# A change to a kernel

A Trainium2 kernel in raw Bass. Each change is traced through the code before it is run; then its result is given, and at the end why.

## The inputs

From the reference program:

~~~python
kernel_name = 'mk_audio_tower_d1_tok_audfeat768_r4_c40f69'
~~~

The reference program's inputs, by name, type and shape:

~~~text
x: float32 [64, 256, 192]
L0_tok_Wq: float32 [8, 16]
L0_tok_bq: float32 [8]
L0_tok_Wkv: float32 [16, 16]
L0_tok_bkv: float32 [8]
L0_attn_Wq: float32 [192, 768]
L0_attn_Wk: float32 [192, 192]
L0_attn_Wv: float32 [192, 192]
L0_attn_Wo: float32 [768, 192]
L0_ffn_in_weight: float32 [768, 192]
L0_ffn_in_bias: float32 [768]
L0_ffn_out_weight: float32 [768, 192]
~~~

## The kernel

This version passes the check below. Parts that the changes do not touch are left out, as marked.

~~~python
from contextlib import ExitStack
import numpy as np
import concourse.bass as bass
from concourse import mybir
ALU = mybir.AluOpType
ACT = mybir.ActivationFunctionType
F32 = mybir.dt.float32
F32R = mybir.dt.float32r
BF16 = mybir.dt.bfloat16
AX_X = mybir.AxisListType.X
P = 128
D = 192
D2 = D - P
DP = 2 * P
T = 16
T2 = T // 2
NH, NKV, HD = 12, 3, 64
REP = NH // NKV
DQ, DKV = NH * HD, NKV * HD
NW = DQ + 2 * P + DKV
V_COLS = slice(NW - DP, NW)
V_OF = DP - DKV
PROJ = (3, 0, 1, 2)
HID = 768
NM = HID // P
SCALE = float(np.float32((HD * 4 / 12) ** -0.5))
TOK_SCALE = float(np.float32(1.0) / np.sqrt(np.float32(D)))
EPS = 1e-5
HEADS = (0, 4, 1, 5, 2, 6, 3, 7, 8, 10, 9, 11)
SLOT = {h: h if h < 8 else (8, 9, 10, 11)[h - 8] for h in range(NH)}
SCORE_ORDER = (8, 4, 9, 5, 0, 6, 1, 7, 2, 10, 3, 11)
BANK_ENDS = (7, 3, 11)
GROUPS = (1, 0, 2)
B32 = 32
NB = P // B32
PIECES = ((0, 8), (8, 4))
NEG = -1e30
HEAD_ROWS = [16 * r + i + 32 * u for r in range(2) for u in range(2) for i in range(16)]
GELU_ORDER = (4, 5, 0, 1, 2, 3)
SWAP = [(i + 16) % 32 for i in range(32)]
# ... lines 41 to 46 left out
    blk = (token[:, None] // T2 == row[None, :] // T2)
    def lanes(low, high, factor):
        rows = (np.concatenate([low, high], 1)[token] * np.float32(factor)).astype(np.float32).T[HEAD_ROWS]
        return np.concatenate([rows, rows], 0)
# ... lines 51 to 57 left out
def program(nc, x, w_tok, b_tok, bq_row, w_att1, w_att2, wo, w_in1, w_in2, b_in, w_out,
            c_ident, c_rope_kc, c_rope_ks, c_rope_qc, c_rope_qs, c_mask, c_blk, out):
    NSEQ = x.shape[0]
    NP = NSEQ // 2
    with ExitStack() as ctx:
        def sb(name, shape, dt=F32):
            return ctx.enter_context(nc.sbuf_tensor(name, shape, dt))
        def sem(name):
            return ctx.enter_context(nc.semaphore(name))
        RING = [ctx.enter_context(nc.psum_tensor(f"ring{a}", [P, 1536], F32)) for a in range(2)]
        B6 = ctx.enter_context(nc.psum_tensor("bank6", [P, 512], F32))
        B7 = ctx.enter_context(nc.psum_tensor("bank7", [P, 512], F32))
        TOK_QK, TOK_REST = RING[1][:, 0:512], RING[1][:, 512:512 + DP]
        TOK_VQ = (B7[:, 0:2 * D], RING[1][:, 1024:1024 + 2 * D])
        TOK_S, TOK_AT, TOK_H = RING[1][:, 512 + DP:1024], B7[:, 0:DP], RING[0][:, 512:512 + 2 * D]
        HIDDEN = (RING[0][:, 1024:1536], B6[:], RING[1][:, 512:1024])
        ATT_Y, ATT_Y0 = RING[1][:, 1024:1024 + D], B6[:, 0:D]
        LAST_T, LAST_Y = (B7[:], RING[1][:, 0:512], B7[:]), B7[:, 0:D]
        FFN_Y, FFN_Y_END = B6[:, 0:2 * D], RING[0][:, 512:512 + 2 * D]
        FIRST_T = (B6[:], B7[:], RING[0][:, 1024:1536])
        V_MM = RING[0][:, 1024:1536].rearrange("p (a c) -> p a c", a=2)
        ident = sb("ident", [P, P])
        rope_kc, rope_ks, rope_qc, rope_qs = (sb(n, [P, P]) for n in ("rope_kc", "rope_ks", "rope_qc", "rope_qs"))
        smask, blk = sb("smask", [P, P]), sb("blk", [P, P // 2])
        half_neg, warm = sb("half_neg", [P, 2]), sb("warm", [P, 2])
        still = sb("still", [P, 2 * D])
        wrep = sb("wrep", [P, 3, T2])
        bd_qk, bd_vqv = sb("bd_qk", [P, P]), sb("bd_vqv", [P, 3, P // 2])
        bqk_row, bias_rows = sb("bqk_row", [P, DP]), sb("bias_rows", [P, 2])
        bias_sc = sb("bias_sc", [P, 1])
        w_raw1, w_raw2 = sb("w_raw1", [P, NW]), sb("w_raw2", [P, NW])
        WH1, WL1, W2S = (sb(n, [P, NW], F32R) for n in ("WH1", "WL1", "W2S"))
# ... lines 90 to 92 left out
        b_hid, wout_sb = sb("b_hid", [P, NM]), sb("wout_sb", [P, NM, D])
# ... lines 94 to 101 left out
        st1, mv1, ve1, rs1 = sb("st1", [P, 2, 6]), sb("mv1", [P, 2, 2]), sb("ve1", [P, 2]), sb("rs1", [P, 2])
        xn = sb("xn", [P, 2, DP])
        XH, XL = sb("XH", [P, 2, 2, P], F32R), sb("XL", [P, 2, 2, P], F32R)
        rot_c, rot_s, qkT = (sb(n, [P, 4, 2, 2, P]) for n in ("rot_c", "rot_s", "qkT"))
        m_neg, e_sum, e_rcp = (sb(n, [P, 2, NH]) for n in ("m_neg", "e_sum", "e_rcp"))
        E, EB, ET = (sb(n, [P, 2, NH * P]) for n in ("E", "EB", "ET"))
        v_tok, v_late, OT = sb("v_tok", [P, 2, DKV]), sb("v_late", [P, DKV]), sb("OT", [P, 2, DQ])
        h2, h2_kept = sb("h2", [P, 2, D]), sb("h2_kept", [P, 2, D])
        st2, mv2, ve2, rs2 = sb("st2", [P, 2, 6]), sb("mv2", [P, 2, 2]), sb("ve2", [P, 2]), sb("rs2", [P, 2])
        hn, off2 = sb("hn", [P, 2, DP]), sb("off2", [P, 1])
        HH, HL = sb("HH", [P, 2, 2, P], F32R), sb("HL", [P, 2, 2, P], F32R)
        G, out_sb = sb("G", [P, NM, 2 * P]), sb("out_sb", [P, 2, D])
        s_const, s_w1, s_w2, s_w3 = sem("s_const"), sem("s_w1"), sem("s_w2"), sem("s_w3")
        s_scaled, s_bd, s_hi, s_lo, s_zero, s_warm = (
            sem(n) for n in ("s_scaled", "s_bd", "s_hi", "s_lo", "s_zero", "s_warm"))
        s_warm_exp, s_padded, s_still, s_low = sem("s_warm_exp"), sem("s_padded"), sem("s_still"), sem("s_low")
        pool_passed, dve_passed = sem("pool_passed"), sem("dve_passed")
        x_loaded = sem("x_loaded")
        qkT_mm, s_mm, aT_mm, h_mm = (sem(n) for n in ("qkT_mm", "s_mm", "aT_mm", "h_mm"))
        vq_mm = sem("vq_mm")
        tqk_out, s_masked, s_max = (sem(n) for n in ("tqk_out", "s_masked", "s_max"))
        t_exp, t_rcp, t_norm = sem("t_exp"), sem("t_rcp"), sem("t_norm")
        aT_out, vq_out, h_out = sem("aT_out"), sem("vq_out"), sem("h_out")
        ln1_st, ln1_mv, ln1_ve, ln1_rs, xn_out = (
            sem(n) for n in ("ln1_st", "ln1_mv", "ln1_ve", "ln1_rs", "xn_out"))
# ... lines 127 to 139 left out
        y_mm, h2_out, h2_copied = sem("y_mm"), sem("h2_out"), sem("h2_copied")
# ... lines 141 to 145 left out
        gelu_out = sem("gelu_out")
        ffn_mm, res_out, stored = sem("ffn_mm"), sem("res_out"), sem("stored")
        x_dram = x.rearrange("s (i r) d -> s r i d", i=2)
        spill = nc.dram_tensor("spill", (2, P, NH * P), F32, kind="Internal").ap()
        block = ctx.enter_context(nc.Block())
        def need(eng, s, value):
            if not isinstance(value, int) or value > 0:
                eng.wait_ge(s, value)
        def wait_apart(eng, passed, *waits):
            for s, v in waits:
                need(eng, s, v)
            eng.sem_inc(passed, 1)
        def run(eng, step):
            step(-1, False, True, False, False)
            step(0, True, True, False, False)
            step(1, True, True, True, False)
            with eng.Fori(2, NP - 1) as p:
                step(p, True, True, True, True)
            step(NP - 1, True, False, True, True)
            step(NP, False, False, True, True)
            step(NP + 1, False, False, False, True)
        @block.sync
        def _(sp):
            def load(n):
                for a in range(2):
                    rows = x_dram[bass.ds(2 * n + a, 1)].rearrange("o r i d -> (o r) i d")
                    sp.dma_start(x_sb[:, :, a, :], rows).then_inc(x_loaded, 16)
                    sp.dma_start(x2_sb[:, :, a * D2:(a + 1) * D2], rows[:, :, P:D]).then_inc(x_loaded, 16)
            def blocks_moved(a, q):
                for k, (s0, heads) in enumerate(PIECES):
                    c = slice(s0 * P, (s0 + heads) * P)
                    sp.wait_ge(blocks_out, 6 * q + 3 * a + 2 + k)
                    need(sp, filled[k], 64 * (2 * (q - 1) + a + 1))
                    sp.dma_start(spill[a, :, c], EB[:, a, c]).then_inc(spilled[k], 16)
                for k, (s0, heads) in enumerate(PIECES):
                    c = slice(s0 * P, (s0 + heads) * P)
                    need(sp, pv_mm, 4 * (q - 1) + 2 * a + k + 1)
                    sp.wait_ge(spilled[k], 16 * (2 * q + a + 1))
                    for j in range(NB):
                        sp.dma_start(ET[j * B32:(j + 1) * B32, a, c].rearrange("r (i e) -> r i e", i=NB),
                                     spill[a, :, c].rearrange("(i r) (j e) -> j r i e", i=NB, j=NB)[j]
                                     ).then_inc(filled[k], 16)
            def load_ahead(n):
                sp.wait_ge(s_mm, n)
                load(n)
            def store(n):
                sp.wait_ge(res_out, n + 1)
                for k in range(2):
                    sp.dma_start(out[bass.ds(2 * n, 2), k * D2:(k + 1) * D2].rearrange("a r d -> r a d"),
                                 out_sb[(1 - k) * D2:(2 - k) * D2]).then_inc(stored, 16)
            def step(p, att, ffn, fin, more):
                if ffn and not (isinstance(p, int) and p == NP):
                    blocks_moved(1, p - 1)
                if more:
                    load_ahead(p + 2)
                if isinstance(p, int) and p == 0:
                    for k in range(2):
                        sp.sem_inc(spilled[k], 16)
                        sp.sem_inc(filled[k], 64)
                elif att:
                    blocks_moved(0, p)
                if fin:
                    store(p - 2)
            load(0)
            for dst, src in ((smask, c_mask), (ident, c_ident), (rope_kc, c_rope_kc), (rope_ks, c_rope_ks),
                             (rope_qc, c_rope_qc), (rope_qs, c_rope_qs)):
                sp.dma_start(dst[:], src).then_inc(s_const, 16)
            step(-1, False, False, False, True)
            step(0, True, False, False, True)
            step(1, True, True, False, True)
            with sp.Fori(2, NP - 2) as p:
                step(p, True, True, True, True)
            step(NP - 2, True, True, True, False)
            step(NP - 1, True, True, True, False)
            step(NP, False, True, True, False)
            step(NP + 1, False, False, True, False)
            sp.wait_ge(stored, 32 * NP)
        @block.scalar
        def _(act):
            for dst, src in ((wrep[:].rearrange("p j s -> p (j s)"), w_tok), (blk[:], c_blk), (bias_rows[:], b_tok),
                             (bqk_row[:, 0:P], bq_row)):
                act.dma_start(dst, src).then_inc(s_w1, 16)
            act.wait_ge(s_zero, 1)
            act.wait_ge(s_warm_exp, 1)
            nc.scalar.activation(warm[:, 1:2], half_neg[:, 0:1], ACT.Exp).then_inc(s_warm_exp, 1)
            act.wait_ge(x_loaded, 64)
            for dst, src in ((w_raw1, w_att1), (w_raw2, w_att2)):
                act.dma_start(dst[:], src).then_inc(s_w2, 16)
            for dst, src in ((win_raw[:, 0:HID], w_in1), (win_raw[:, HID:2 * HID], w_in2), (b_hid[:], b_in),
                             (wo_sb[:], wo.rearrange("(m r) d -> r m d", r=P)),
                             (wout_sb[:], w_out.rearrange("(m r) d -> r m d", r=P))):
                act.dma_start(dst, src).then_inc(s_w3, 16)
            def step(p, att, tok, ffn, fin):
                n = p + 1
                att_first = isinstance(p, int) and p == 0
                def score_exp(a, k):
                    g = GROUPS[k]
                    act.wait_ge(max_out, 6 * p + 3 * a + k + 1)
                    for s in range(REP * g, REP * (g + 1)):
                        last = nc.scalar.activation(E[:, a, s * P:(s + 1) * P], RING[a][:, s * P:(s + 1) * P], ACT.Exp,
                                                    bias=m_neg[:, a, s:s + 1], accum_out=e_sum[:, a, s:s + 1])
                    last.then_inc(exp_out, 1)
                def heads_out(q):
                    for b, c in enumerate((slice(0, 512), slice(512, DQ))):
                        heads = (c.stop - c.start) // P
                        act.wait_ge(pv_mm, 4 * q + b + 1)
                        nc.scalar.copy(OT[:, 0, c].rearrange("p (h i c) -> p h i c", h=heads, i=NB),
                                       RING[0][:, c].rearrange("p (i h c) -> p h i c", h=heads, i=NB)).then_inc(OT_out, 1)
                def tok_vq(i):
                    act.wait_ge(vq_mm, 2 * n + i + 1)
                    for k, (dst, bias) in enumerate(((t_v, bias_rows[:, 1:2]), (t_q, bias_sc[:]))):
                        r0 = (i ^ k) * (P // 2)
                        rows = slice(r0, r0 + P // 2)
                        nc.scalar.activation(dst[rows], TOK_VQ[i][rows].rearrange("p (a d) -> p a d", a=2),
                                             ACT.Identity, bias=bias[rows]).then_inc(vq_out, 1)
                def first_copied(k):
                    g = GROUPS[k]
                    s0, heads = PIECES[g // 2]
                    h0 = REP * g - s0
                    act.wait_ge(first_mm, k + 1)
                    nc.scalar.copy(
                        ET[:, 0, s0 * P:(s0 + heads) * P].rearrange("p (i h c) -> p h i c", i=NB, h=heads)[:, h0:h0 + REP],
                        FIRST_T[k].rearrange("p (h i c) -> p h i c", h=REP, i=NB)).then_inc(first_out, 1)
                if att and not att_first:
                    act.wait_ge(s_warm_exp, p + 1)
                    nc.scalar.activation(warm[:, 1:2], half_neg[:, 0:1], ACT.Exp).then_inc(s_warm_exp, 1)
                if ffn:
                    act.wait_ge(ln2_off, p)
                    need(act, hT_mm, p - 1)
                    nc.scalar.activation(hn[:, 0, 0:D], h2[:, 0, :], ACT.Identity, scale=rs2[:, 0:1], bias=off2[:])
                    nc.scalar.activation(hn[:, 0, D:DP], h2[:, 0, P:D], ACT.Identity, scale=rs2[:, 0:1],
                                         bias=off2[:]).then_inc(hn_out[0], 1)
                if att:
                    act.wait_ge(h_out, p + 1)
                    need(act, h2_out, 2 * p - 1)
                    nc.scalar.copy(h_cur[0][:], h_next[:, 0, :]).then_inc(h_kept[0], 1)
                    nc.scalar.copy(h_wait[:], h_next[:, 1, :]).then_inc(h_moved, 1)
                if tok:
                    if isinstance(p, int) and p == -1:
                        act.wait_ge(s_scaled, 4)
                    tok_vq(0)
                    tok_vq(1)
                    if isinstance(p, int) and p == -1:
                        act.wait_ge(s_w2, 16 * 2)
                        nc.scalar.copy(WH1[:], w_raw1[:]).then_inc(s_hi, 1)
                    act.wait_ge(s_max, n + 1)
                    for a in range(2):
                        nc.scalar.activation(t_e[:, a, :], t_s[:, a, :], ACT.Exp, bias=t_neg[:, a:a + 1],
# ... lines 294 to 300 left out
                if tok:
                    act.wait_ge(aT_mm, n + 1)
                    nc.scalar.copy(t_aT[:].rearrange("p a c -> p (a c)"), TOK_AT).then_inc(aT_out, 1)
                if att_first:
# ... lines 305 to 310 left out
                if att:
                    act.wait_ge(v_out, p + 1)
                    need(act, pv_mm, 4 * p)
                    nc.scalar.copy(v_late[:], v_tok[:, 1]).then_inc(v_kept, 1)
                    act.wait_ge(h_moved, p + 1)
                    need(act, h2_out, 2 * p)
                    nc.scalar.copy(h_cur[1][:], h_wait[:]).then_inc(h_kept[1], 1)
                if ffn:
                    act.wait_ge(hT_mm, p)
                    nc.scalar.copy(HH[:].rearrange("p c a t -> p (c a t)"), B7[:]).then_inc(HH_out, 1)
                if att_first:
# ... lines 322 to 328 left out
                if tok:
                    act.wait_ge(xT_mm, n + 1)
                    nc.scalar.copy(XH[:].rearrange("p c a t -> p (c a t)"), B7[:]).then_inc(XH_out, 1)
                    if isinstance(p, int) and p == -1:
                        act.wait_ge(s_w3, 16 * 5)
                        nc.scalar.copy(FH1[:], win_raw[:, 0:HID]).then_inc(s_hi, 1)
                        nc.scalar.copy(F2S[:], win_raw[:, HID:2 * HID]).then_inc(s_hi, 1)
                if att_first:
                    score_exp(1, 1)
                    score_exp(1, 2)
                if ffn:
                    act.wait_ge(s_warm, p)
                    nc.scalar.activation(warm[:, 0:1], warm[:, 0:1], ACT.Gelu).then_inc(s_warm, 1)
                    for m in GELU_ORDER if att else range(NM):
                        act.wait_ge(hid_mm, 3 * (p - 1) + m // 2 + 1)
                        nc.scalar.activation(G[:, m, :], HIDDEN[m // 2][:, (m % 2) * DP:(m % 2 + 1) * DP], ACT.Gelu,
                                             bias=b_hid[:, m:m + 1]).then_inc(gelu_out, 1)
            run(act, step)
        @block.gpsimd
        def _(pool):
            nc.gpsimd.memset(half_neg[:], -0.5).then_inc(s_zero, 1)
            nc.gpsimd.memset(warm[:, 0:1], 0.0).then_inc(s_warm, 1)
            nc.gpsimd.memset(warm[:, 1:2], 0.0).then_inc(s_warm_exp, 1)
            nc.gpsimd.memset(still[:], 0.0).then_inc(s_still, 1)
            def step(p, att, tok, ffn, fin):
                n = p + 1
                def rstd2(done, a):
                    wait_apart(pool, pool_passed, (ln2_mv, done))
                    nc.gpsimd.tensor_scalar(ve2[:, a:a + 1], mv2[:, a, 1:2], EPS, None, ALU.add).then_inc(ln2_ve, 1)
                    pool.wait_ge(ln2_ve, done)
                    nc.gpsimd.tensor_tensor(rs2[:, a:a + 1], ve2[:, a:a + 1], half_neg[:, 0:1],
                                            ALU.pow).then_inc(ln2_rs, 1)
                    if a == 0:
                        wait_apart(pool, pool_passed, (ln2_rs, done))
                        nc.gpsimd.tensor_scalar(off2[:], mv2[:, a, 0:1], rs2[:, a:a + 1], -1.0,
                                                ALU.mult, ALU.mult).then_inc(ln2_off, 1)
                def rotated(a, i, done):
                    b = PROJ[i]
                    pool.wait_ge(rot_out, 4 * p + i + 1)
                    sin = (rope_ks if b == 3 else rope_qs)[:].rearrange("p (o t) -> p o t", o=1).broadcast_to([P, 2, P])
                    nc.gpsimd.tensor_tensor(rot_s[:, b, :, a], rot_s[:, b, :, a], sin, ALU.mult).then_inc(sin_out, 1)
                    pool.wait_ge(sin_out, 8 * p + done)
                    nc.gpsimd.tensor_tensor(qkT[:, b, :, a], rot_c[:, b, :, a], rot_s[:, b, :, a],
                                            ALU.add).then_inc(q_out, 1)
                def probs(a, k, q):
                    g = GROUPS[k]
                    pool.wait_ge(rcp_out, 6 * q + 3 * a + k + 1)
                    e = E[:, a, 512 * g:512 * (g + 1)].rearrange("p (h k) -> p h k", h=REP)
                    r = e_rcp[:, a, REP * g:REP * (g + 1)].rearrange("p (h o) -> p h o", o=1).broadcast_to([P, REP, P])
                    nc.gpsimd.tensor_tensor(e, e, r, ALU.mult).then_inc(prob_out, 1)
                if ffn:
                    rstd2(2 * p - 1, 0)
                if att:
                    need(pool, sc_mm, 6 * p)
                    for i in range(4):
                        rotated(0, i, i + 1)
                    for i in range(4):
                        rotated(1, i, i + 5)
                if att and not (isinstance(p, int) and p == 0):
                    probs(0, 1, p)
                    probs(0, 2, p)
                if ffn:
                    rstd2(2 * p, 1)
                    wait_apart(pool, pool_passed, (h2_out, 2 * p), (res_out, p - 1))
                    nc.gpsimd.tensor_copy(h2_kept[:], h2[:]).then_inc(h2_copied, 1)
                if isinstance(p, int) and p == -1:
                    pool.wait_ge(s_hi, 2)
                    nc.gpsimd.tensor_tensor(W2S[D2:P, :], w_raw2[D2:P, :], W2S[D2:P, :].bitcast(F32),
                                            ALU.subtract).then_inc(s_low, 1)
                    pool.wait_ge(s_low, 1)
                if tok:
                    wait_apart(pool, pool_passed, (ln1_mv, 2 * n + 2))
                    nc.gpsimd.tensor_scalar(ve1[:], mv1[:, :, 1], EPS, None, ALU.add).then_inc(ln1_ve, 1)
                    pool.wait_ge(ln1_ve, n + 1)
                    nc.gpsimd.tensor_tensor(rs1[:], ve1[:], half_neg[:], ALU.pow).then_inc(ln1_rs, 1)
                if att:
                    for k in range(NKV):
                        probs(1, k, p)
                if isinstance(p, int) and p == -1:
                    pool.wait_ge(s_hi, 4)
                    nc.gpsimd.tensor_tensor(F2S[D2:P, :], win_raw[D2:P, HID:2 * HID], F2S[D2:P, :].bitcast(F32),
                                            ALU.subtract).then_inc(s_low, 1)
                    pool.wait_ge(s_low, 2)
            run(pool, step)
        @block.vector
        def _(dve):
            for a in range(2):
                nc.vector.memset(qT2[(1 - a) * D2:(2 - a) * D2, a, :], 0.0).then_inc(s_padded, 1)
            dve.wait_ge(s_w1, 16 * 4)
            nc.vector.tensor_scalar(wrep[:, 0, :], wrep[:, 0, :], TOK_SCALE, None, ALU.mult).then_inc(s_scaled, 1)
            nc.vector.tensor_scalar(bias_sc[:], bias_rows[:, 0:1], TOK_SCALE, None, ALU.mult).then_inc(s_scaled, 1)
            nc.vector.tensor_scalar(bqk_row[:, 0:P], bqk_row[:, 0:P], TOK_SCALE, None, ALU.mult).then_inc(s_scaled, 1)
            nc.vector.memset(bqk_row[:, P:DP], 0.0).then_inc(s_scaled, 1)
            dve.wait_ge(s_scaled, 4)
            blk_v = blk[:].rearrange("p (b s) -> p b s", s=T2)
            for j, dst in ((0, bd_qk[:, 0:P // 2]), (1, bd_qk[:, P // 2:P]),
                           (2, bd_vqv[:, 0]), (0, bd_vqv[:, 1]), (2, bd_vqv[:, 2])):
                nc.vector.tensor_tensor(dst.rearrange("p (b s) -> p b s", s=T2), blk_v,
                                        wrep[:, j:j + 1, :].broadcast_to([P, 8, T2]), ALU.mult).then_inc(s_bd, 1)
            def attention_lo():
                dve.wait_ge(s_hi, 1)
                nc.vector.tensor_tensor(WL1[:], w_raw1[:], WH1[:].bitcast(F32), ALU.subtract).then_inc(s_lo, 1)
            def ffn_lo():
                dve.wait_ge(s_hi, 3)
                nc.vector.tensor_tensor(FL1[:], win_raw[:, 0:HID], FH1[:].bitcast(F32), ALU.subtract).then_inc(s_lo, 1)
            def stats(src, st, mv, a, s_st, s_mv, done):
                nc.vector.bn_stats(st[:, a, :], src[:, a, :]).then_inc(s_st, 1)
                wait_apart(dve, dve_passed, (s_st, done))
                nc.vector.bn_aggr(mv[:, a, :], st[:, a, :]).then_inc(s_mv, 1)
            def normalise(src, mean_var, rs, dst, a):
                nc.vector.tensor_scalar(dst[:, a, 0:D], src[:, a, :], mean_var[:, a, 0:1], rs[:, a:a + 1],
                                        ALU.subtract, ALU.mult)
                return nc.vector.tensor_scalar(dst[:, a, D:DP], src[:, a, P:D], mean_var[:, a, 0:1], rs[:, a:a + 1],
                                               ALU.subtract, ALU.mult)
            def step(p, att, tok, ffn, fin):
                n = p + 1
                att_first = isinstance(p, int) and p == 0
                att_last = isinstance(p, int) and p == NP - 1
                def rotate(i):
                    b = PROJ[i]
                    if i == 0:
                        need(dve, q_out, 8 * p)
                    dve.wait_ge(qk_mm, 4 * p + i + 1)
                    src = RING[0][:, 512 * (i % 2):512 * (i % 2 + 1)]
                    cos = (rope_kc if b == 3 else rope_qc)[:].rearrange("p (o t) -> p o t", o=1).broadcast_to([P, 4, P])
                    nc.vector.tensor_tensor(rot_c[:, b].rearrange("p c a t -> p (c a) t"),
                                            src.rearrange("p (x t) -> p x t", t=P), cos, ALU.mult)
                    nc.vector.stream_shuffle(rot_s[:, b].rearrange("p c a t -> p (c a t)"), src, SWAP).then_inc(rot_out, 1)
                def v_out_of_psum():
                    need(dve, v_kept, p)
                    need(dve, pv_mm, 4 * (p - 1) + 2)
                    dve.wait_ge(v_mm, p + 1)
                    nc.vector.tensor_copy(v_tok[:], V_MM[:, :, V_OF:DP]).then_inc(v_out, 1)
                def key_max(a, which):
                    for k in which:
                        g = GROUPS[k]
                        dve.wait_ge(sc_mm, 6 * p + 3 * a + k + 1)
                        nc.vector.tensor_reduce(
                            m_neg[:, a, REP * g:REP * (g + 1)],
                            RING[a][:, 512 * g:512 * (g + 1)].rearrange("p (h k) -> p h k", k=P),
                            AX_X, ALU.max, negate=True).then_inc(max_out, 1)
                def blocks_turned(a, k, q):
                    g = GROUPS[k]
# ... lines 472 to 482 left out
                def sums_inverted(a, k, q):
                    g = GROUPS[k]
                    dve.wait_ge(exp_out, 6 * q + 3 * a + k + 1)
                    own = slice(REP * g, REP * (g + 1))
                    nc.vector.reciprocal(e_rcp[:, a, own], e_sum[:, a, own]).then_inc(rcp_out, 1)
                def normalised(k, q):
                    g = GROUPS[k]
                    dve.wait_ge(rcp_out, 6 * q + k + 1)
                    e = E[:, 0, 512 * g:512 * (g + 1)].rearrange("p (h k) -> p h k", h=REP)
                    r = e_rcp[:, 0, REP * g:REP * (g + 1)].rearrange("p (h o) -> p h o", o=1).broadcast_to([P, REP, P])
                    nc.vector.tensor_tensor(e, e, r, ALU.mult).then_inc(norm_out, 1)
                def last_copied(k):
                    g = GROUPS[k]
                    s0, heads = PIECES[g // 2]
                    h0 = REP * g - s0
                    dve.wait_ge(last_mm, k + 1)
                    nc.vector.tensor_copy(
                        ET[:, 1, s0 * P:(s0 + heads) * P].rearrange("p (i h c) -> p h i c", i=NB, h=heads)[:, h0:h0 + REP],
                        LAST_T[k].rearrange("p (h i c) -> p h i c", h=REP, i=NB)).then_inc(last_out, 1)
                def heads_out(q, ring=RING[1]):
                    for b, c in enumerate((slice(0, 512), slice(512, DQ))):
                        heads = (c.stop - c.start) // P
                        dve.wait_ge(pv_mm, 4 * q + 2 + b + 1)
                        nc.vector.tensor_copy(OT[:, 1, c].rearrange("p (h i c) -> p h i c", h=heads, i=NB),
                                              ring[:, c].rearrange("p (i h c) -> p h i c", h=heads, i=NB)
                                              ).then_inc(OT1_out, 1)
                def attention_added(a, done):
                    dve.wait_ge(y_mm, done)
                    if a == 0:
                        need(dve, hn_out[0], (done - 1) // 2 if isinstance(done, int) else p)
                    y = ATT_Y
                    if att_first and a == 0:
                        y = ATT_Y0
                    if a == 1 and not att:
                        y = LAST_Y
                    nc.vector.tensor_tensor(h2[:, a, :], y, h_cur[a][:], ALU.add).then_inc(h2_out, 1)
                def attention_stats(a, done):
                    dve.wait_ge(h2_out, done)
                    stats(h2, st2, mv2, a, ln2_st, ln2_mv, done)
                def ffn_result():
                    dve.wait_ge(ffn_mm, 2 * (p - 1))
                    need(dve, stored, 32 * (p - 2))
                    dve.wait_ge(h2_copied, p - 1)
                    y = FFN_Y_END if isinstance(p, int) and p == NP + 1 else FFN_Y
                    nc.vector.tensor_tensor(out_sb[:], y.rearrange("p (a d) -> p a d", a=2), h2_kept[:],
                                            ALU.add).then_inc(res_out, 1)
                def x_lo():
                    dve.wait_ge(XH_out, n + 1)
                    nc.vector.tensor_tensor(XL[:].rearrange("p c a t -> p (c a t)"), B7[:],
                                            XH[:].rearrange("p c a t -> p (c a t)").bitcast(F32),
                                            ALU.subtract).then_inc(XL_out, 1)
                def h_added():
                    dve.wait_ge(h_mm, n + 1)
                    need(dve, h_moved, n)
                    nc.vector.tensor_tensor(h_next[:], TOK_H.rearrange("p (a d) -> p a d", a=2), t_q[:],
                                            ALU.add).then_inc(h_out, 1)
                def h_stats():
                    dve.wait_ge(h_out, n + 1)
                    for a in range(2):
                        nc.vector.bn_stats(st1[:, a, :], h_next[:, a, :]).then_inc(ln1_st, 1)
                    wait_apart(dve, dve_passed, (ln1_st, 2 * n + 2))
                    for a in range(2):
                        nc.vector.bn_aggr(mv1[:, a, :], st1[:, a, :]).then_inc(ln1_mv, 1)
                def x_normalised():
                    dve.wait_ge(ln1_rs, n + 1)
                    need(dve, xT_mm, n)
                    for a in range(2):
                        normalise(h_next, mv1, rs1, xn, a).then_inc(xn_out, 1)
# ... lines 551 to 559 left out
                if tok:
                    dve.wait_ge(qkT_mm, n + 1)
                    if isinstance(p, int) and p == -1:
                        dve.wait_ge(s_bd, 5)
                    nc.vector.tensor_tensor(qkT1[:], TOK_QK.rearrange("p (a c) -> p a c", a=2),
                                            bqk_row[:].rearrange("p (o c) -> p o c", o=1).broadcast_to([P, 2, DP]), ALU.add)
                    for a in range(2):
                        own = slice(a * D2, (a + 1) * D2)
                        nc.vector.tensor_tensor(qT2[own, a, :], TOK_REST[own, 0:P], bqk_row[own, 0:P], ALU.add)
                    nc.vector.tensor_copy(kT2[:], TOK_REST[:, P:DP]).then_inc(tqk_out, 1)
                if att:
                    v_out_of_psum()
                if tok:
# ... lines 573 to 575 left out
                    nc.vector.tensor_tensor(t_s[:], TOK_S.rearrange("p (a c) -> p a c", a=2),
                                            smask[:].rearrange("p (o c) -> p o c", o=1).broadcast_to([P, 2, P]),
                                            ALU.add).then_inc(s_masked, 1)
                    dve.wait_ge(s_masked, n + 1)
                    nc.vector.tensor_reduce(t_neg[:], t_s[:], AX_X, ALU.max, negate=True).then_inc(s_max, 1)
                if att:
                    key_max(0, (0,))
                if tok:
# ... lines 584 to 587 left out
                    nc.vector.tensor_tensor(t_a[:], t_e[:], t_rs[:].rearrange("p (a o) -> p a o", o=1).broadcast_to([P, 2, P]),
                                            ALU.mult).then_inc(t_norm, 1)
                    if isinstance(p, int) and p == -1:
                        attention_lo()
# ... lines 592 to 621 left out
                if ffn:
                    dve.wait_ge(ln2_rs, 2 * p)
                    need(dve, hT_mm, p - 1)
                    normalise(h2, mv2, rs2, hn, 1).then_inc(hn_out[1], 1)
                if tok and not att_first:
                    h_added()
                if att:
                    key_max(1, (0,))
                if att_first:
                    x_normalised()
                if ffn:
                    dve.wait_ge(HH_out, p)
                    nc.vector.tensor_tensor(HL[:].rearrange("p c a t -> p (c a t)"), B7[:],
                                            HH[:].rearrange("p c a t -> p (c a t)").bitcast(F32),
                                            ALU.subtract).then_inc(HL_out, 1)
                if fin:
                    ffn_result()
                if att:
                    key_max(1, (1,))
                if tok and not att_first:
                    h_stats()
                if att:
                    key_max(1, (2,))
                    sums_inverted(1, 0, p)
                if tok and not att_first:
                    x_normalised()
                if att_first:
                    x_lo()
# ... lines 650 to 674 left out
        def _(pe):
            def group(out_ap, terms):
                for i, (lhsT, rhs) in enumerate(terms):
                    last = nc.tensor.matmul(out_ap, lhsT, rhs, start=(i == 0), stop=(i == len(terms) - 1))
                return last
            def step(p, att, tok, ffn, fin):
# ... lines 681 to 685 left out
                def qk_projected(i):
# ... lines 687 to 692 left out
                    for half in range(2):
                        c = slice((2 * b + half) * P, (2 * b + half + 1) * P)
                        for k, (w, r) in enumerate(((WH1, xh[0]), (WL1, xh[0]), (W2S, xh[1]), (WH1, xl[0]), (W2S, xl[1]))):
                            if i == 0 and half == 0 and k == 3:
                                pe.wait_ge(XL_out, p + 1)
                            last = nc.tensor.matmul(RING[0][:, 512 * (i % 2) + half * DP:512 * (i % 2) + (half + 1) * DP],
                                                    w[:, c], r, start=(k == 0), stop=(k == 4))
                    last.then_inc(qk_mm, 1)
                def v_projected():
                    if fin:
                        pe.wait_ge(gelu_out, 6 * (p - 2) + 4)
                    for a in range(2):
                        last = group(V_MM[:, a], [(t[:, k, a], w[:, V_COLS]) for t, k, w in
                                                  ((XH, 0, WH1), (XH, 0, WL1), (XH, 1, W2S), (XL, 0, WH1), (XL, 1, W2S))])
                    last.then_inc(v_mm, 1)
                def ffn_second(a, q, ms=range(NM)):
                    for m in ms:
                        if ends and q == NP - 1:
                            pe.wait_ge(gelu_out, 6 * q + m + 1)
                        elif m == 0:
                            pe.wait_ge(gelu_out, 6 * q + 6)
                        y = FFN_Y_END if ends and q == NP - 1 else FFN_Y
                        last = nc.tensor.matmul(y[:, a * D:(a + 1) * D], G[:, m, a * P:(a + 1) * P], wout_sb[:, m, :],
                                                start=(m == 0), stop=(m == NM - 1))
                    if NM - 1 in ms:
                        last.then_inc(ffn_mm, 1)
                def scores(a):
                    pe.wait_ge(q_out, 8 * p + 4 * a + 4)
                    if a == 0:
                        pe.wait_ge(v_out, p + 1)
                    elif tok:
                        pe.wait_ge(s_masked, n + 1)
                    for h in SCORE_ORDER:
                        if a == 1 and h == 8:
                            need(pe, h2_out, 2 * p)
                        t, half = divmod(HEADS.index(h), 2)
                        if h == 10:
# ... lines 730 to 767 left out
                def first_probs_turned(k):
                    g = GROUPS[k]
                    pe.wait_ge(norm_out, k + 1)
                    for h in range(REP):
                        c = slice((REP * g + h) * P, (REP * g + h + 1) * P)
                        last = nc.tensor.transpose(FIRST_T[k][:, h * P:(h + 1) * P], E[:, 0, c], ident[:])
                    last.then_inc(first_mm, 1)
                def last_probs_turned(k):
                    g = GROUPS[k]
                    pe.wait_ge(prob_out, 5 * p + 3 + k - 2)
                    if k == 2:
                        pe.wait_ge(last_out, 1)
                    for h in range(REP):
                        c = slice((REP * g + h) * P, (REP * g + h + 1) * P)
                        last = nc.tensor.transpose(LAST_T[k][:, h * P:(h + 1) * P], E[:, 1, c], ident[:])
                    last.then_inc(last_mm, 1)
                def kept_warm(count):
                    for _ in range(count):
                        nc.tensor.matmul(B6[:, 0:2 * D], still[:, 0:P], still[:], start=True, stop=True)
# ... lines 787 to 812 left out
                def tok_qk():
                    pe.wait_ge(x_loaded, 64 * (n + 1))
                    if ffn:
                        pe.wait_ge(exp_out, 6 * p)
                    if fin:
                        pe.wait_ge(gelu_out, 6 * (p - 2) + 2)
                    for i in range(2):
                        dst = TOK_REST.rearrange("p (b c) -> p b c", b=4)[:, qk_columns[i]]
                        nc.tensor.matmul(dst, x2_sb[:, i], bd_qk[:], start=True, stop=True)
                    for i in range(2):
                        for a in range(2):
                            dst = TOK_QK[:, a * DP:(a + 1) * DP].rearrange("p (b c) -> p b c", b=4)[:, qk_columns[i]]
                            last = nc.tensor.matmul(dst, x_sb[:, i, a, 0:P], bd_qk[:], start=True, stop=True)
                    last.then_inc(qkT_mm, 1)
                def tok_vq():
                    need(pe, h2_out, 2 * p - 1)
                    for i, bank in enumerate(TOK_VQ):
                        nc.tensor.matmul(bank, bd_vqv[:, i:i + 2].rearrange("p b c -> p (b c)"),
                                         x_sb[:, i].rearrange("p a d -> p (a d)"), start=True, stop=True).then_inc(vq_mm, 1)
                def tok_scores():
                    if isinstance(p, int) and p == -1:
                        pe.wait_ge(s_padded, 2)
                    pe.wait_ge(tqk_out, n + 1)
                    for a in range(2):
                        last = group(TOK_S[:, a * P:(a + 1) * P], (
                            (qkT1[:, a, 0:P], qkT1[:, a, P:DP]), (qT2[:, a], kT2[:])))
                    last.then_inc(s_mm, 1)
                def tok_probs_turned():
                    if first == "tok":
                        pe.wait_ge(s_const, 16 * 6)
                    pe.wait_ge(t_norm, n + 1)
                    for a in range(2):
                        last = nc.tensor.transpose(TOK_AT[:, a * P:(a + 1) * P], t_a[:, a, :], ident[:])
                    last.then_inc(aT_mm, 1)
                def tok_h():
                    if att:
                        pe.wait_ge(exp_out, 6 * p + 1)
                    pe.wait_ge(aT_out, n + 1)
                    for a in range(2):
                        last = nc.tensor.matmul(TOK_H[:, a * D:(a + 1) * D], t_aT[:, a, :], t_v[:, a, :],
                                                start=True, stop=True)
                    last.then_inc(h_mm, 1)
                def x_turned():
                    for a in range(2):
                        pe.wait_ge(xn_out, 2 * n + a + 1)
                        for c in range(2):
                            last = nc.tensor.transpose(B7[:, (2 * c + a) * P:(2 * c + a + 1) * P],
                                                       xn[:, a, c * P:(c + 1) * P], ident[:])
                    last.then_inc(xT_mm, 1)
                def hn_turned():
                    pe.wait_ge(hn_out[0], p)
                    pe.wait_ge(hn_out[1], p)
                    if tok:
                        pe.wait_ge(aT_out, n + 1)
                    else:
                        pe.wait_ge(XL_out, NP)
                    for c in range(2):
                        for a in range(2):
                            last = nc.tensor.transpose(B7[:, (2 * c + a) * P:(2 * c + a + 1) * P],
                                                       hn[:, a, c * P:(c + 1) * P], ident[:])
                    last.then_inc(hT_mm, 1)
                def output(a, q):
# ... lines 875 to 879 left out
                    elif last_pair:
                        pe.wait_ge(last_out, 3)
                    else:
                        pe.wait_ge(h2_out, 2 * q + 1)
                    y = ATT_Y0 if first == "att" else ATT_Y
                    if a == 1 and last_pair:
                        y = LAST_Y
                    for t in range(6):
                        if t % 4 == 0:
                            pe.wait_ge(OT_out if a == 0 else OT1_out, 2 * q + t // 4 + 1)
                        last = nc.tensor.matmul(y, OT[:, a, t * P:(t + 1) * P], wo_sb[:, t, :],
                                                start=(t == 0), stop=(t == 5))
                    last.then_inc(y_mm, 1)
                if first == "tok":
                    pe.wait_ge(s_still, 1)
                    kept_warm(2)
                    pe.wait_ge(s_bd, 5)
                if first == "att":
                    pe.wait_ge(s_lo, 1)
                    pe.wait_ge(s_low, 1)
                if att:
                    qk_projected(0)
                    qk_projected(1)
                if tok:
                    tok_qk()
                if att:
                    qk_projected(2)
                    qk_projected(3)
                if tok:
# ... lines 909 to 961 left out
def laid_out(x, tok_Wq, tok_bq, tok_Wkv, tok_bkv, Wq, Wk, Wv, Wo, in_weight, in_bias, out_weight):
# ... lines 963 to 967 left out
    return {
        "x": x,
        "w_tok": np.tile(np.concatenate([tok_Wq.T, tok_Wkv.T], axis=1), (P // T, 1)),
        "b_tok": np.tile(np.stack([tok_bq, tok_bkv], axis=1), (P // T2, 1)),
        "bq_row": np.tile(tok_bq[None, :], (P, P // T2)),
# ... lines 973 to 978 left out
_INS = ["x", "L0_tok_Wq", "L0_tok_bq", "L0_tok_Wkv", "L0_tok_bkv", "L0_attn_Wq", "L0_attn_Wk", "L0_attn_Wv",
        "L0_attn_Wo", "L0_ffn_in_weight", "L0_ffn_in_bias", "L0_ffn_out_weight"]
def kernel(**inputs):
# ... lines 982 to 988 left out
    for name, a in list(given.items()) + list(const_tables().items()):
        a = _np.ascontiguousarray(a)
        arrays[f"in_{name}_dram"] = a
        args.append(nc.dram_tensor(f"in_{name}_dram", a.shape, _mybir.dt.from_np(a.dtype), kind="ExternalInput").ap())
    out = nc.dram_tensor("out_dram", (64, 128, 192), _mybir.dt.float32, kind="ExternalOutput").ap()
# ... lines 994 to 997 left out
~~~

## The check

Each version is built for the chip and then run in the instruction-level simulator with its race detector on. The run must end, and the outputs must be finite and agree with the reference within bounds. A version can fail by a data race, a semaphore race, a deadlock, NaN or inf, wrong values, a read of memory that it has not written, or a refusal by the build. The simulator fills memory that was never written with NaN and refuses most reads of bytes that still belong to an earlier tile. The race detector takes semaphore waits and drains, with what follows from them, as order. Queue order serves between TensorE's matmuls and transposes, except in the row-tile case below; on another engine it does not order a compute instruction's write after an earlier compute instruction's read, whatever the distance. It also counts as data races, when nothing orders them, two engines on one PSUM bank and 32-partition quadrant, reads included; two matmuls from different row tiles of one tiling mode into one bank and quadrant; and two Pool instructions in which different Q7 cores both read or both write the same 16 partitions, the cores being counted from each operand's start partition. A wait on an engine's compute instruction covers its earlier compute instructions. Most reads of SBUF or PSUM bytes last written under another tensor's name are refused, padding included.

## Change 1, to the kernel above

~~~diff
--- before.py
+++ after.py
@@ -73,7 +73,7 @@
         HIDDEN = (RING[0][:, 1024:1536], B6[:], RING[1][:, 512:1024])
         ATT_Y, ATT_Y0 = RING[1][:, 1024:1024 + D], B6[:, 0:D]
         LAST_T, LAST_Y = (B7[:], RING[1][:, 0:512], B7[:]), B7[:, 0:D]
-        FFN_Y, FFN_Y_END = B6[:, 0:2 * D], RING[0][:, 512:512 + 2 * D]
+        FFN_Y, FFN_Y_END = B6[:, 0:2 * D], (RING[0][:, 0:D], RING[0][:, 512:512 + D])
         FIRST_T = (B6[:], B7[:], RING[0][:, 1024:1536])
         V_MM = RING[0][:, 1024:1536].rearrange("p (a c) -> p a c", a=2)
         ident = sb("ident", [P, P])
@@ -111,6 +111,7 @@
         hn, off2 = sb("hn", [P, 2, DP]), sb("off2", [P, 1])
         HH, HL = sb("HH", [P, 2, 2, P], F32R), sb("HL", [P, 2, 2, P], F32R)
         G, out_sb = sb("G", [P, NM, 2 * P]), sb("out_sb", [P, 2, D])
+        s_w0, s_res, s_last, s_last_act = sem("s_w0"), sem("s_res"), sem("s_last"), sem("s_last_act")
         s_const, s_w1, s_w2, s_w3 = sem("s_const"), sem("s_w1"), sem("s_w2"), sem("s_w3")
         s_scaled, s_bd, s_hi, s_lo, s_zero, s_warm = (
             sem(n) for n in ("s_scaled", "s_bd", "s_hi", "s_lo", "s_zero", "s_warm"))
@@ -188,6 +189,11 @@
             def load_ahead(n):
                 sp.wait_ge(s_mm, n)
                 load(n)
+            def store_last(k):
+                for a in range(2):
+                    sp.wait_ge(s_res, a + 1)
+                    sp.dma_start(out[2 * NP - 2 + a, k * D2:(k + 1) * D2],
+                                 out_sb[(1 - k) * D2:(2 - k) * D2, a]).then_inc(s_last, 16)
             def store(n):
                 sp.wait_ge(res_out, n + 1)
                 for k in range(2):
@@ -206,6 +212,8 @@
                     blocks_moved(0, p)
                 if fin:
                     store(p - 2)
+            for dst, src in ((wrep[:].rearrange("p j s -> p (j s)"), w_tok), (blk[:], c_blk)):
+                sp.dma_start(dst, src).then_inc(s_w0, 16)
             load(0)
             for dst, src in ((smask, c_mask), (ident, c_ident), (rope_kc, c_rope_kc), (rope_ks, c_rope_ks),
                              (rope_qc, c_rope_qc), (rope_qs, c_rope_qs)):
@@ -218,12 +226,13 @@
             step(NP - 2, True, True, True, False)
             step(NP - 1, True, True, True, False)
             step(NP, False, True, True, False)
-            step(NP + 1, False, False, True, False)
-            sp.wait_ge(stored, 32 * NP)
+            store_last(0)
+            sp.wait_ge(stored, 32 * (NP - 1))
+            sp.wait_ge(s_last, 16 * 2)
+            sp.wait_ge(s_last_act, 16 * 2)
         @block.scalar
         def _(act):
-            for dst, src in ((wrep[:].rearrange("p j s -> p (j s)"), w_tok), (blk[:], c_blk), (bias_rows[:], b_tok),
-                             (bqk_row[:, 0:P], bq_row)):
+            for dst, src in ((bqk_row[:, 0:P], bq_row), (bias_rows[:], b_tok)):
                 act.dma_start(dst, src).then_inc(s_w1, 16)
             act.wait_ge(s_zero, 1)
             act.wait_ge(s_warm_exp, 1)
@@ -344,6 +353,9 @@
                         nc.scalar.activation(G[:, m, :], HIDDEN[m // 2][:, (m % 2) * DP:(m % 2 + 1) * DP], ACT.Gelu,
                                              bias=b_hid[:, m:m + 1]).then_inc(gelu_out, 1)
             run(act, step)
+            for a in range(2):
+                act.wait_ge(s_res, a + 1)
+                act.dma_start(out[2 * NP - 2 + a, D2:2 * D2], out_sb[0:D2, a]).then_inc(s_last_act, 16)
         @block.gpsimd
         def _(pool):
             nc.gpsimd.memset(half_neg[:], -0.5).then_inc(s_zero, 1)
@@ -414,17 +426,19 @@
         def _(dve):
             for a in range(2):
                 nc.vector.memset(qT2[(1 - a) * D2:(2 - a) * D2, a, :], 0.0).then_inc(s_padded, 1)
-            dve.wait_ge(s_w1, 16 * 4)
+            dve.wait_ge(s_w0, 16 * 2)
             nc.vector.tensor_scalar(wrep[:, 0, :], wrep[:, 0, :], TOK_SCALE, None, ALU.mult).then_inc(s_scaled, 1)
-            nc.vector.tensor_scalar(bias_sc[:], bias_rows[:, 0:1], TOK_SCALE, None, ALU.mult).then_inc(s_scaled, 1)
-            nc.vector.tensor_scalar(bqk_row[:, 0:P], bqk_row[:, 0:P], TOK_SCALE, None, ALU.mult).then_inc(s_scaled, 1)
-            nc.vector.memset(bqk_row[:, P:DP], 0.0).then_inc(s_scaled, 1)
-            dve.wait_ge(s_scaled, 4)
+            dve.wait_ge(s_scaled, 1)
             blk_v = blk[:].rearrange("p (b s) -> p b s", s=T2)
             for j, dst in ((0, bd_qk[:, 0:P // 2]), (1, bd_qk[:, P // 2:P]),
                            (2, bd_vqv[:, 0]), (0, bd_vqv[:, 1]), (2, bd_vqv[:, 2])):
                 nc.vector.tensor_tensor(dst.rearrange("p (b s) -> p b s", s=T2), blk_v,
                                         wrep[:, j:j + 1, :].broadcast_to([P, 8, T2]), ALU.mult).then_inc(s_bd, 1)
+            dve.wait_ge(s_w1, 16 * 2)
+            nc.vector.tensor_scalar(bias_sc[:], bias_rows[:, 0:1], TOK_SCALE, None, ALU.mult).then_inc(s_scaled, 1)
+            nc.vector.tensor_scalar(bqk_row[:, 0:P], bqk_row[:, 0:P], TOK_SCALE, None, ALU.mult).then_inc(s_scaled, 1)
+            nc.vector.memset(bqk_row[:, P:DP], 0.0).then_inc(s_scaled, 1)
+            dve.wait_ge(s_scaled, 4)
             def attention_lo():
                 dve.wait_ge(s_hi, 1)
                 nc.vector.tensor_tensor(WL1[:], w_raw1[:], WH1[:].bitcast(F32), ALU.subtract).then_inc(s_lo, 1)
@@ -519,12 +533,17 @@
                 def attention_stats(a, done):
                     dve.wait_ge(h2_out, done)
                     stats(h2, st2, mv2, a, ln2_st, ln2_mv, done)
+                def last_result(a):
+                    dve.wait_ge(ffn_mm, 2 * NP - 1 + a)
+                    need(dve, stored, 32 * (NP - 1))
+                    dve.wait_ge(h2_copied, NP)
+                    nc.vector.tensor_tensor(out_sb[:, a], FFN_Y_END[a], h2_kept[:, a],
+                                            ALU.add).then_inc(s_res, 1)
                 def ffn_result():
                     dve.wait_ge(ffn_mm, 2 * (p - 1))
                     need(dve, stored, 32 * (p - 2))
                     dve.wait_ge(h2_copied, p - 1)
-                    y = FFN_Y_END if isinstance(p, int) and p == NP + 1 else FFN_Y
-                    nc.vector.tensor_tensor(out_sb[:], y.rearrange("p (a d) -> p a d", a=2), h2_kept[:],
+                    nc.vector.tensor_tensor(out_sb[:], FFN_Y.rearrange("p (a d) -> p a d", a=2), h2_kept[:],
                                             ALU.add).then_inc(res_out, 1)
                 def x_lo():
                     dve.wait_ge(XH_out, n + 1)
@@ -634,7 +653,10 @@
                     nc.vector.tensor_tensor(HL[:].rearrange("p c a t -> p (c a t)"), B7[:],
                                             HH[:].rearrange("p c a t -> p (c a t)").bitcast(F32),
                                             ALU.subtract).then_inc(HL_out, 1)
-                if fin:
+                if isinstance(p, int) and p == NP + 1:
+                    last_result(0)
+                    last_result(1)
+                elif fin:
                     ffn_result()
                 if att:
                     key_max(1, (1,))
@@ -711,8 +733,8 @@
                             pe.wait_ge(gelu_out, 6 * q + m + 1)
                         elif m == 0:
                             pe.wait_ge(gelu_out, 6 * q + 6)
-                        y = FFN_Y_END if ends and q == NP - 1 else FFN_Y
-                        last = nc.tensor.matmul(y[:, a * D:(a + 1) * D], G[:, m, a * P:(a + 1) * P], wout_sb[:, m, :],
+                        y = FFN_Y_END[a] if ends and q == NP - 1 else FFN_Y[:, a * D:(a + 1) * D]
+                        last = nc.tensor.matmul(y, G[:, m, a * P:(a + 1) * P], wout_sb[:, m, :],
                                                 start=(m == 0), stop=(m == NM - 1))
                     if NM - 1 in ms:
                         last.then_inc(ffn_mm, 1)
@@ -826,6 +848,8 @@
                     last.then_inc(qkT_mm, 1)
                 def tok_vq():
                     need(pe, h2_out, 2 * p - 1)
+                    if first == "tok":
+                        pe.wait_ge(s_bd, 5)
                     for i, bank in enumerate(TOK_VQ):
                         nc.tensor.matmul(bank, bd_vqv[:, i:i + 2].rearrange("p b c -> p (b c)"),
                                          x_sb[:, i].rearrange("p a d -> p (a d)"), start=True, stop=True).then_inc(vq_mm, 1)
@@ -893,7 +917,7 @@
                 if first == "tok":
                     pe.wait_ge(s_still, 1)
                     kept_warm(2)
-                    pe.wait_ge(s_bd, 5)
+                    pe.wait_ge(s_bd, 2)
                 if first == "att":
                     pe.wait_ge(s_lo, 1)
                     pe.wait_ge(s_low, 1)
~~~

### Trace

**Step 1. Hunks in order.**
- `FFN_Y_END` becomes a pair: `RING[0][:, 0:D]` (ring 0, bank 0) and `RING[0][:, 512:512 + D]` (ring 0, bank 1).
- New semaphores `s_w0`, `s_res`, `s_last`, `s_last_act`.
- SP gains `store_last(k)`: per `a`, one DMA from `out_sb[(1 - k) * D2:(2 - k) * D2, a]` on `s_last`.
- SP loads `wrep` and `blk` first, on `s_w0`.
- SP's tail: `step(NP + 1, ...)` goes, `store_last(0)` and three waits come.
- ACT's first loads shrink to `bqk_row` and `bias_rows` on `s_w1`.
- ACT's tail: two DMAs of `out_sb[0:D2, a]` on `s_last_act`.
- DVE's setup: `wrep` scaled and `bd_*` built first, bias work after.
- DVE: `last_result(a)` added; `ffn_result` always uses `FFN_Y`; the call site branches on `p == NP + 1`.
- PE: `ffn_second` takes `FFN_Y_END[a]`; `tok_vq` waits `s_bd` 5; the opening wait falls to `s_bd` 2.

**Step 2. Setup loads.** Who writes `wrep` and `blk` before DVE reads them? SP issues two DMAs of 16 each on `s_w0`, with no wait before them, and DVE waits `s_w0 >= 32`. The DMA page of the Trainium skill says only the full count means that all data has landed; 32 is the whole total, so sharing one semaphore does no harm. ACT now issues two DMAs on `s_w1`, and the later `dve.wait_ge(s_w1, 16 * 2)` is again the whole total. ACT issues these before any of its waits, so DVE cannot hang there.

**Step 3. Scaling before use.** The first `tensor_scalar` on `wrep[:, 0, :]` brings `s_scaled` to 1, and `dve.wait_ge(s_scaled, 1)` precedes the `bd` products. Only this instruction can have raised it by then, since the other three come later on the same engine. The products with j = 0 therefore read scaled values; j = 1 and 2 read columns that only the DMA wrote. The first setup read of bias data follows the `s_w1` wait. `bqk_row[:, 0:P]` is scaled in place once, `[:, P:DP]` is cleared, and `dve.wait_ge(s_scaled, 4)` covers both before the token step adds `bqk_row`.

**Step 4. ACT's use of biases.** ACT reads `bias_rows[:, 1:2]` and `bias_sc` in `tok_vq`. At p = -1 it does `act.wait_ge(s_scaled, 4)` first. The fourth increment comes after DVE's `s_w1` wait, so both the DMA data and `bias_sc` are ordered by transitivity.

**Step 5. PE and `s_bd`.** Is 2 enough for `tok_qk`? The loop's first two destinations are `bd_qk[:, 0:P // 2]` and `bd_qk[:, P // 2:P]`, all of `bd_qk`. One engine makes the increments in order, so 2 means these two. `tok_qk` reads only `bd_qk` and x data, the latter after `x_loaded` 64. `tok_vq` with i = 0 reads `bd_vqv[:, 0:2]` and with i = 1 `[:, 1:3]`, three blocks from increments 3 to 5; the new `s_bd` 5 stands in front when `first == "tok"`. Later steps inherit it by PE program order. `first` is already read by the sibling function `tok_probs_turned`, so the name is in scope. DVE reaches increment 5 without waiting for PE, so there is no cycle.

**Step 6. Who else holds ring 0, bank 0 at the end?** This bank holds projections, scores and the P·V output that ACT's `heads_out` reads from `RING[0][:, 0:512]`; DVE's `heads_out` may be given another ring by its parameter. Could `ffn_second(0, NP - 1)` write bank 0 while one of these still reads? Its `gelu_out` wait is `6 * q + m + 1` with q = NP - 1. Those GELUs need `hid_mm` of the last pair, which is fed by `HH` and `HL`; these come after `hn_turned`, which waits `hn_out[0]` and `hn_out[1]` at NP. The latter needs `ln2_rs` 2·NP, hence `h2_out` 2·NP, hence `y_mm` of both sequences, whose `output` waits `OT_out` and `OT1_out`. So both heads copies are finished whichever ring they read. The bodies of `ffn_first` and `output` are partly left out, but the printed waits carry this chain.

The hidden outputs are in ring 0 bank 2, B6 and ring 1 bank 1; `kept_warm` writes B6. None touches ring 0 banks 0 or 1.

**Step 7. GELU order and accumulation.** At p = NP `att` is false, so ACT goes through `range(NM)` and the count 6q + m + 1 does name block m. Each half starts with `start=(m == 0)`. The PSUM page of the Trainium skill says a first matmul clears the bits of its own 2 KiB bank only; the halves now have separate banks, so even interleaving them would keep each sum. Columns 0:192 of a bank are 768 bytes.

**Step 8. `last_result` counts.** `ffn_mm` rises twice per pair; after NP - 1 pairs it is 2·NP - 2. The a = 0 half makes it 2·NP - 1 and the a = 1 half 2·NP, provided the halves finish in that order; the call is in left-out lines, and the old sum does not settle it. The natural order is a = 0 then 1, with nothing printed against it. While DVE reads bank 0, PE may write bank 1: different banks, so no conflict.

`h2_copied` reaches NP, as Pool copies in steps 1 to NP. Shapes are `[P, 192]` throughout, with one PSUM input and one SBUF input, legal on VectorE.

**Step 9. Overwriting `out_sb`.** SP's `store(p - 2)` runs for p = 2 to NP, that is n = 0 to NP - 2, giving 32·(NP - 1) on `stored`. `last_result` waits for exactly this, so no old DMA still reads `out_sb`. `ffn_result` at p = NP gives `res_out` NP - 1, which is what `store(NP - 2)` waits for; Pool's last copy waits `res_out` NP - 1 too. The removed NP-th `res_out` increment was for `store(NP - 1)`, which is gone.

**Step 10. The final stores.** NP = 32 and `2 * NP - 2 + a` is 62 and 63, within 64. The old store sent partitions 64:128 to rows 0:64 and 0:64 to rows 64:128. `store_last(0)` sends `out_sb[64:128, a]` to rows 0:64; ACT sends `out_sb[0:64, a]` to rows 64:128. All four quarters are covered once, with `[64, 192]` on each side. `s_res` 1 and 2 come from DVE in order. SP waits 32 on `s_last` and 32 on `s_last_act`, the full totals, and `stored` at 32·(NP - 1), which is reachable.

**Step 11. Weighing.** No fault has been found. The riskiest new access is the matmul into ring 0 bank 0, closed by `pe.wait_ge(gelu_out, 6 * q + m + 1)` through the chain of step 6. The remaining doubt is the unseen call order of `ffn_second` and readers of `s_w1` or `res_out` in left-out lines. The forecast is a pass.

Verdict before the run: it passes the check (chance of passing: 88 in 100).

### Result

The version passed the check. It also gave the right result on a Trainium2 chip.

## Why change 1 passed

A near version failed with a data race:

~~~text
PsumBankConflict: PSUM bank conflict (core 0): DVE READ(ring0) and the earlier PE WRITE(ring0) both use PSUM bank 1, partitions 0-31, and nothing orders them: the earlier instruction is PE instruction #5153 and engine DVE is only synchronized with PE instructions through #5147.
Prior Instruction I-2579 :  PE Matmult wait:S[gelu_out]>=192 out=[dt.float32@ring0_set+704:[[1536, 128], [1, 192]]] in=[dt.float32@wout_sb_set+960:[[1152, 128], [1, 192]], dt.float32@G_set+1408:[[1536, 128], [1, 128]]] start_tensor_calc=False stop_tensor_calc=True tile_size=(128, 128) tile_position=(0, 0)  update:S[ffn_mm]++1
[cut]
~~~

From that version to this one:

~~~diff
--- before.py
+++ after.py
@@ -74,5 +74,5 @@
         ATT_Y, ATT_Y0 = RING[1][:, 1024:1024 + D], B6[:, 0:D]
         LAST_T, LAST_Y = (B7[:], RING[1][:, 0:512], B7[:]), B7[:, 0:D]
-        FFN_Y, FFN_Y_END = B6[:, 0:2 * D], RING[0][:, 512:512 + 2 * D]
+        FFN_Y, FFN_Y_END = B6[:, 0:2 * D], (RING[0][:, 0:D], RING[0][:, 512:512 + D])
         FIRST_T = (B6[:], B7[:], RING[0][:, 1024:1536])
         V_MM = RING[0][:, 1024:1536].rearrange("p (a c) -> p a c", a=2)
@@ -538,5 +538,5 @@
                     need(dve, stored, 32 * (NP - 1))
                     dve.wait_ge(h2_copied, NP)
-                    nc.vector.tensor_tensor(out_sb[:, a], FFN_Y_END[:, a * D:(a + 1) * D], h2_kept[:, a],
+                    nc.vector.tensor_tensor(out_sb[:, a], FFN_Y_END[a], h2_kept[:, a],
                                             ALU.add).then_inc(s_res, 1)
                 def ffn_result():
@@ -734,6 +734,6 @@
                         elif m == 0:
                             pe.wait_ge(gelu_out, 6 * q + 6)
-                        y = FFN_Y_END if ends and q == NP - 1 else FFN_Y
-                        last = nc.tensor.matmul(y[:, a * D:(a + 1) * D], G[:, m, a * P:(a + 1) * P], wout_sb[:, m, :],
+                        y = FFN_Y_END[a] if ends and q == NP - 1 else FFN_Y[:, a * D:(a + 1) * D]
+                        last = nc.tensor.matmul(y, G[:, m, a * P:(a + 1) * P], wout_sb[:, m, :],
                                                 start=(m == 0), stop=(m == NM - 1))
                     if NM - 1 in ms:
~~~

The place most easily broken is the overlap that the change creates. `last_result(0)` waits only `dve.wait_ge(ffn_mm, 2 * NP - 1 + a)`, that is 63 with NP = 32, so VectorE reads the a = 0 half while TensorE may still be running the six a = 1 matmuls.

It holds because `FFN_Y_END` is now `(RING[0][:, 0:D], RING[0][:, 512:512 + D])`, one half in bank 0 and the other in bank 1, and both the read and the matmul use `FFN_Y_END[a]`.

The near version kept both halves in `RING[0][:, 512:512 + 2 * D]`, all in bank 1. Its message names the VectorE read of ring0 and a matmul at `ring0_set+704`; 704 is 512 + 192, the a = 1 half. That matmul waits `S[gelu_out]>=192`, which is 6·31 + 5 + 1, so it is m = 5, the last. VectorE was synchronized through #5147 and the matmul is #5153, six later. Disjoint columns did not help.

The rule is the check's own, two engines on one bank and quadrant, and the message repeats it. The PSUM page of the Trainium skill also says that a different address in the same bank and quadrant still collides. The earlier kernel read both halves only after `ffn_mm` reached 2·NP.

The trace in hindsight. The forecast was right. Step 8 decided it: PE may write bank 1 while VectorE reads bank 0. Step 11 ranked the reuse of ring 0 bank 0 as riskiest; the near version's failure lay in the sharing of one bank, which step 8 closed. Step 6 leaned on the body of `output`, which is partly left out, and on that of `ffn_first`, of which no line is printed, and step 8 guessed the order of the two halves from left-out lines. The near message agrees with that order, since VectorE was released six matmuls before the last a = 1 matmul. The passing run settles, for the check, the doubts over hidden readers of `s_w1` and `res_out`; the chip run is a separate right result.

To carry over. When a wait is loosened so that one engine reads the first half of a PSUM result while TensorE still writes the second, check that the halves lie in different banks; disjoint columns of one bank and quadrant are not enough.
